# Two LSTM layers with a non-local attention block and feed-forward network

A Trainium2 kernel in raw Bass, and a series of changes to it. Each change is traced through the code, then its result is given.

The kernel runs two recurrent layers step by step over chunks of eight time steps. PE adds bias, input and recurrent products for the four gates in PSUM, ACT applies the sigmoids and tanhs, and DVE updates the cell state and writes each hidden state to `ring`, `h_hi` and `h_lo`. Attention products fill the gaps of layer 1 and of layer 2's first two chunks, and the feed-forward products fill the gaps of layer 2, where SP streams residual inputs in and finished chunks out. The gate banks have two halves, so the next chunk's columns are seeded by ACT and projected by PE while the current chunk is stepped through. Counting semaphores such as `h_ready`, `hi_ready`, `seeded`, `o_done`, `relu_done` and `y_copied` order all engines, including accesses that only share a PSUM bank.

## The inputs

The reference program's inputs, by name, type and shape:

~~~text
x: float32 [16, 128, 128]
cond_1024: float32 [16, 128]
L0_cond_Wx: float32 [128, 512]
L0_cond_Wh: float32 [128, 512]
L0_cond_b: float32 [512]
L0_attn_W_theta: float32 [32, 128]
L0_attn_W_phi: float32 [32, 128]
L0_attn_W_g: float32 [128, 128]
L0_cond2_Wx: float32 [128, 512]
L0_cond2_Wh: float32 [128, 512]
L0_cond2_b: float32 [512]
L0_ffn_W1: float32 [128, 512]
L0_ffn_b1: float32 [512]
L0_ffn_W2: float32 [512, 128]
L0_ffn_b2: float32 [128]
~~~

## The kernel

This version passes the check below. Parts that the changes do not touch are left out, as marked.

~~~python
import math
from contextlib import ExitStack
import concourse.bass as bass
from concourse import mybir
def build(nc, x, cond, l1_wx, l1_wh, l1_b, w_theta, w_phi, w_g,
          l2_wx, l2_wh, l2_b, f_w1, f_b1, f_w2, f_b2, out):
    f32 = mybir.dt.float32
    bf16 = mybir.dt.bfloat16
    f16 = mybir.dt.float16
    ALU = mybir.AluOpType
    ACT = mybir.ActivationFunctionType
    NB, T, D = x.shape
    H = D
    LAT = w_theta.shape[0]
    P = 128
    CH = P // NB
    NCH = T // CH
    ITER = NCH // 2
    STEPS = 2 * CH
    NJ = f_w1.shape[1] // P
    FILL1 = [0, 4, 1, 2, 1, 4, 2, 4]
    FILL2 = [2, 2, 1, 2, 2, 2, 3, 3]
    GI, GF, GO, GG = range(4)
    SEEDED = [GG, GI, GO]
    SC_OUT = 1.0 / math.sqrt(D)
    Z_UNIT = 2.0 ** 10
    W_LOW, W_HIGH = 2.0 ** 8, 2.0 ** 18
    i32 = mybir.dt.int32
    EXPONENT = 0x7F800000
    ctx = ExitStack()
    with ctx:
        def sb(name, shape, dt=f32):
            return ctx.enter_context(nc.sbuf_tensor(name, shape, dt))
        def ps(name):
            return ctx.enter_context(nc.psum_tensor(name, [P, 512], f32))
        def sem(name):
            return ctx.enter_context(nc.semaphore(name))
# ... lines 38 to 102 left out
        def shared_cols(p, g):
            if g == GO:
                return bankV[:, (2 + p) * P:(3 + p) * P]
            return (gbank if g == GG else ibank)[:, p * P:(p + 1) * P]
# ... lines 107 to 173 left out
        def gate_cols(g):
            return slice(g * H, (g + 1) * H)
        x_ctb = x.rearrange("b (c t) d -> c t b d", t=CH)
        out_tb = out.rearrange("b (c t) d -> c t b d", t=CH)
        def h_unit(layer):
            return scale[layer][:, 0:1]
        def w_unit(layer):
            return scale[layer][:, 1:2]
        def h_back(layer):
            return scale[layer][:, 2:3]
        def pair_back(layer):
            return scale[layer][:, 3:4]
        def part(layer, which, g):
            return wh_parts[layer][:, which, gate_cols(g)]
# ... lines 188 to 191 left out
        PARTS = [2 + 3, 3 + 2]
        SCALED = 10
        SET2 = 1 + 2 + 1
        def at(eng, value):
            return value if isinstance(value, int) else eng.snap(value)
        @block.sync
        def _(sp):
            sp.dma_start(x_rows[:, 0, :], x_ctb[0]).then_inc(rows_loaded[0], 16)
            sp.dma_start(cond_rows[:], cond).then_inc(cond_loaded, 16)
            sp.wait_ge(bias1_cleared, 1)
            sp.dma_start(bias[0][0:1, :], l1_b.unsqueeze(0)).then_inc(bias1_loaded, 16)
            sp.dma_start(x_rows[:, 1, :], x_ctb[1]).then_inc(rows_loaded[1], 16)
            sp.sem_inc(rows_moved[0], 32)
            sp.sem_inc(rows_moved[1], 16)
            def move_rows(c, slot):
                sp.wait_ge(rows_kept, c + 3 + (c == NCH - 1))
                sp.dma_start(rows_t[c * CH:(c + 1) * CH, :, :], rows[:, slot, :]).then_inc(rows_moved[slot], 16)
            for c in range(NCH):
                if c < NCH - 1:
                    sp.wait_ge(x_transposed, c + 1)
                    sp.dma_start(x_rows[:, c % 2, :], x_ctb[min(c + 2, NCH - 1)]).then_inc(rows_loaded[c % 2], 16)
                if c >= 1:
                    move_rows(c - 1, c % 2)
            move_rows(NCH - 1, 0)
            sp.sem_inc(y_stored[0], 16)
            sp.sem_inc(y_stored[1], 32)
            for slot in range(2):
                sp.sem_inc(xres_loaded[slot], 16)
                sp.sem_inc(xin_loaded[slot], 16)
            sp.wait_ge(x2_done, NB // 2)
            def bring(i, half):
                c = i * 2 + half
                sp.wait_ge(y_ready, c)
                sp.dma_start(xres[:, half:half + 1, :], x2T[:, bass.ds(c, 1), :]).then_inc(xres_loaded[half], 16)
                sp.wait_ge(x2_projected, c)
                sp.dma_start(xin[:, 1 - half:2 - half, :], x2T[:, bass.ds(c + 1, 1), :]
                             ).then_inc(xin_loaded[1 - half], 16)
            def store(c, slot, count):
                sp.wait_ge(y_copied, count + 1)
                sp.dma_start(out_tb[c], y_sb[:, slot, :]).then_inc(y_stored[slot], 16)
            sp.dma_start(xres[:, 1, :], x2T[:, 1, :]).then_inc(xres_loaded[1], 16)
            store(0, 0, 2)
            with sp.Fori(1, ITER) as i:
                bring(i, 0)
                c1 = sp.snap(i * 2 - 1)
                sp.wait_ge(y_copied, c1 + 3)
                sp.dma_start(out_tb[bass.ds(c1, 1)].rearrange("o t b d -> (o t) b d"), y_sb[:, 1, :]
                             ).then_inc(y_stored[1], 16)
                bring(i, 1)
                c2 = sp.snap(i * 2)
                sp.wait_ge(y_copied, c2 + 3)
                sp.dma_start(out_tb[bass.ds(c2, 1)].rearrange("o t b d -> (o t) b d"), y_sb[:, 0, :]
                             ).then_inc(y_stored[0], 16)
            store(NCH - 1, 1, NCH + 1)
            for slot in range(2):
                sp.wait_ge(y_stored[slot], 16 * (NCH // 2 + 1 + slot))
        @block.gpsimd
        def _(pool):
            nc.gpsimd.memset(ident[:], 0.0).then_inc(ident_ready, 1)
            pool.wait_ge(ident_ready, 1)
            nc.gpsimd.affine_select(out=ident[:], in_=ident[:], compare_op=ALU.not_equal, fill=1.0, base=0,
                                    pattern=[[-1, P]], channel_multiplier=1).then_inc(ident_ready, 1)
            nc.gpsimd.memset(wtp[:], 0.0).then_inc(wtp_cleared, 1)
            pool.wait_ge(wtp_cleared, 1)
            pool.dma_start(wtp[0:LAT, 0, :], w_theta).then_inc(attn_w_loaded, 16)
            pool.dma_start(wtp[0:LAT, 1, :], w_phi).then_inc(attn_w_loaded, 16)
            pool.dma_start(wg_rows[:], w_g).then_inc(attn_w_loaded, 16)
            nc.gpsimd.memset(bias[1][:], 0.0).then_inc(bias2_cleared, 1)
            pool.wait_ge(bias2_cleared, 1)
            pool.dma_start(bias[1][0:1, :], l2_b.unsqueeze(0)).then_inc(weights2_loaded, 16)
            pool.dma_start(wx[1][:], l2_wx).then_inc(weights2_loaded, 16)
            pool.dma_start(wh[1][:], l2_wh).then_inc(wh2_loaded, 16)
            pool.dma_start(w1[:], f_w1).then_inc(weights2_loaded, 16)
            pool.dma_start(w2[:], f_w2.rearrange("(j p) d -> p j d", p=P)).then_inc(weights2_loaded, 16)
            pool.dma_start(b1[:], f_b1.rearrange("(j p) -> p j", p=P),
                           allow_slow_non_contiguous=True).then_inc(weights2_loaded, 16)
            pool.dma_start(b2[:], f_b2.unsqueeze(0).broadcast_to([P, D])).then_inc(weights2_loaded, 16)
            nc.gpsimd.memset(x2T[:, NCH, :], 0.0).then_inc(set2_ready, 1)
            nc.gpsimd.memset(rows[:, 0, :], 0.0).then_inc(rows_cleared, 1)
        UP_BANKS = [bankU, gbank, fbank[0], cell]
        @block.tensor
        def _(pe):
            def gate_out(p, g):
                return fbank[p][:, 0:P] if g == GF else shared_cols(p, g)
            def step_out(p, t, g):
                return gate_out(p, g)[:, NB * t:NB * t + NB]
            def bias_gate(layer, p, g, start=False):
                return nc.tensor.matmul(gate_out(p, g), bias[layer][:, gate_cols(g)], ones[:],
                                        start=start or g == GF, stop=False, skip_group_check=True)
            def project_gate(layer, p, g, tile):
                return nc.tensor.matmul(gate_out(p, g), wx[layer][:, gate_cols(g)], tile,
                                        start=False, stop=False, skip_group_check=True)
            warm_four = warm_w[:].unsqueeze(1).broadcast_to([P, 4, P])
            warm_three = warm_w[:].unsqueeze(1).broadcast_to([P, 3, P])
            def keep_warm(n):
                for k in range(n):
                    nc.tensor.matmul(fbank[k % 2][:, :], warm_w[:], warm_four, start=True, stop=True)
            def fill(p, n):
                for _ in range(n):
                    nc.tensor.matmul(fbank[1 - p][:, P:4 * P], warm_w[:], warm_three, start=False, stop=True,
                                     skip_group_check=True)
            def initial(layer, g):
                return nc.tensor.matmul(step_out(0, 0, g), wh[layer][:, gate_cols(g)], h0[:], start=False,
                                        stop=True, skip_group_check=True)
            def top_product(layer, out, made=2):
                pe.wait_ge(scale_made[layer], made)
                nc.tensor.matmul(out, ones[:], w_diag[:], start=True, stop=True).then_inc(top_ready[layer], 1)
            def step(layer, s, count, o_parts=None, after_seeds={}, x2_read=None):
                p, t = s // CH, s % CH
                def passes(h, g, parts):
                    if h is h_hi and 0 in parts and g in after_seeds:
                        pe.wait_ge(seeded, after_seeds[g])
                    for part in parts:
                        last = nc.tensor.matmul(step_out(p, t, g), wh_parts[layer][:, part, gate_cols(g)],
                                                h[:, (s - 1) % STEPS, :],
                                                start=False, stop=True, skip_group_check=True)
                    return last
                pe.wait_ge(h_ready[layer], count)
                nc.tensor.matmul(step_out(p, t, GF), whf[layer][:], ring[:, (s - 1) % STEPS, :],
                                 start=False, stop=True, skip_group_check=True).then_inc(f_ready[layer], 1)
                pe.wait_ge(hi_ready[layer], count)
                passes(h_hi, GG, (0, 1))
                passes(h_hi, GI, (0,))
                pe.wait_ge(lo_ready[layer], count)
                passes(h_lo, GG, (0, 1)).then_inc(g_ready[layer], 1)
                passes(h_hi, GI, (1,))
                passes(h_lo, GI, (0, 1)).then_inc(i_ready[layer], 1)
                if o_parts:
                    pe.wait_ge(parts_ready[layer], o_parts)
                if x2_read:
                    pe.wait_ge(x2_first, x2_read)
                passes(h_hi, GO, (0, 1))
                passes(h_lo, GO, (0, 1)).then_inc(o_ready[layer], 1)
            first_two = hist[:, 0:2, :].rearrange("p c n -> p (c n)")
            pe.wait_ge(consts_ready, 1)
# ... lines 327 to 329 left out
            pe.wait_ge(rows_loaded[0], 16)
            nc.tensor.transpose(bankU[:, 0:P], x_rows[:, 0, :], ident[:]).then_inc(x_transposed, 1)
            fill(0, 1)
            pe.wait_ge(cond_loaded, 16)
# ... lines 334 to 344 left out
            pe.wait_ge(wx1_loaded, 16)
            project_gate(0, 0, GG, xT[:, 0, :]).then_inc(g_ready[0], 1)
            project_gate(0, 0, GI, xT[:, 0, :]).then_inc(i_ready[0], 1)
            nc.tensor.matmul(bankV[:, :], zeros[:, 0:P], warm_four, start=True, stop=True, skip_group_check=True)
            bias_gate(0, 0, GO)
            initial(0, GO)
            project_gate(0, 0, GO, xT[:, 0, :]).then_inc(o_ready[0], 1)
            bias_gate(0, 0, GF)
            project_gate(0, 0, GF, xT[:, 0, :]).then_inc(f_ready[0], 1)
            pe.wait_ge(attn_w_loaded, 48)
            nc.tensor.matmul(bankY[:, 0:P], wtp[:, 1, :], wtp[:, 0, :], start=True, stop=True)
# ... lines 356 to 361 left out
            def row_products(half, bank):
                nc.tensor.matmul(bank[:, 0:2 * D], ring[:, CH * half:CH * half + CH, :].rearrange("p t b -> p (t b)"),
                                 proj[:].rearrange("p a n -> p (a n)"), start=True, stop=True).then_inc(rows_ready, 1)
# ... lines 365 to 367 left out
            def early_attention(values, c0, q0, n):
                return nc.tensor.matmul(bankV[:, q0:q0 + n], values, scores[:, c0:c0 + n],
                                        start=False, stop=True, skip_group_check=True)
            def rhs(i, p):
                return xT[:, bass.ds(i * 2 + (p + 1), 1), :].rearrange("p c n -> p (c n)")
            def beside1(i, s, first=False, last=False):
                p, t = s // CH, s % CH
                if t == 0:
                    pe.wait_ge(rows_loaded[1 - p], i * 16 + 16 * (p + 1))
                    nc.tensor.transpose(bankU[:, 0:P], x_rows[:, 1 - p, :], ident[:]).then_inc(x_transposed, 1)
                if s == 2 and first:
                    pe.wait_ge(rows_kept, 1)
                    pe.sem_inc(rows_ready, 1)
                if t == 0 and not (first and s == 0):
                    pe.wait_ge(rows_kept, i * 2 + (p + 1))
                    row_products(1 - p, bankY)
                if t == 0:
                    if first and s == 0:
                        pe.wait_ge(scale_made[0], 3)
                    bias_gate(int(last), 1 - p, GF)
                if t == 2:
                    pe.wait_ge(xT_kept, i * 2 + (p + 2))
                    nc.tensor.matmul(bankU[:, 0:2 * P], proj_at[:], first_two, start=True, stop=True
                                     ).then_inc(queries_ready, 1)
                if t == 4:
                    pe.wait_ge(queries_kept, i * 2 + (p + 1))
                    pe.wait_ge(rows_kept, i * 2 + (p + 2))
                    score_products(0, ring[:, CH * (1 - p):CH * (2 - p), :].rearrange("p t b -> p (t b)"), 0, 2 * P
                                   ).then_inc(scores_ready, 1)
                if t == 2 and not last:
                    project_gate(0, 1 - p, GF, rhs(i, p))
                if first and s == 5:
                    pe.wait_ge(scale_made[1], 5)
                    pe.wait_ge(weights2_loaded, 96)
                    for k, g in enumerate(SEEDED):
                        nc.tensor.matmul(bankU[:, k * P:(k + 1) * P], bias[1][:, gate_cols(g)], ones[:],
                                         start=True, stop=True).then_inc(bias_spread, 1)
                else:
                    fill(p, FILL1[t])
                if last:
                    fill(p, {2: 1, 3: 1, 4: 1}.get(t, 0))
                    due = {3: (GG,), 5: (GI,), 7: (GO,)}
                elif first and p == 0:
                    due = {3: (GG,), 4: (GI,), 5: (GO,)}
                else:
                    due = {3: (GG, GI), 4: (GO,)}
                for g in due.get(t, ()):
                    pe.wait_ge(seeded, t - 2 if first and p == 0 else i * 6 + (3 * p + 3))
                    pe.wait_ge(o_done[0], i * STEPS + (s + 1))
                    if last:
                        initial(1, g)
                    else:
                        project_gate(0, 1 - p, g, rhs(i, p))
                if first and s < 3:
                    pe.wait_ge(o_done[0], s + 1)
                    bias_gate(0, 1, SEEDED[s]).then_inc(bias_spread, 1)
                if t == 6:
                    pe.wait_ge(scores_kept, i * 2 + (p + 1))
                    pe.wait_ge(o_done[0], i * STEPS + (s + 1))
                    early_attention(rows[:, p, D:2 * D], 0, 0, 2 * P)
            def seeds_before(c, t):
                return {1: {GG: c * 3 + 1, GI: c * 3 + 2}, 2: {GO: c * 3 + 3}}.get(t, {})
            for s in range(STEPS):
# ... lines 431 to 439 left out
                if s == 4:
                    top_product(1, bankU[:, 2 * P:3 * P], 4)
            with pe.Fori(1, ITER - 1) as i:
                for s in range(STEPS):
                    step(0, s, i * STEPS + s, after_seeds=seeds_before(i * 2 + s // CH, s % CH))
                    beside1(i, s)
            for s in range(STEPS):
                if s == CH - 1:
                    pe.wait_ge(set2_ready, SET2)
                step(0, s, (ITER - 1) * STEPS + s, after_seeds=seeds_before(NCH - 2 + s // CH, s % CH))
                beside1(ITER - 1, s, last=s >= CH)
            last_keys = ring[:, CH:STEPS, :].rearrange("p t b -> p (t b)")
            pe.wait_ge(h_ready[0], T)
            score_products(0, last_keys, 0, P).then_inc(scores_ready, 1)
            nc.tensor.matmul(bankU[:, D:2 * D], last_keys, proj[:, 1, :], start=True, stop=True
                             ).then_inc(rows_ready, 1)
            nc.tensor.matmul(fbank[1][:, 0:D], last_keys, proj[:, 0, :], start=True, stop=True).then_inc(rows_ready, 1)
            fill(1, 1)
            pe.wait_ge(rows_kept, NCH + 2)
            pe.wait_ge(scores_kept, NCH + 1)
            early_attention(rows[:, 0, D:2 * D], 0, 0, P).then_inc(early_attn_ready, 1)
            pe.wait_ge(rows_kept, NCH + 3)
            bias_gate(1, 1, GF)
            fill(1, 1)
            pe.wait_ge(x2_first, 1)
            project_gate(1, 0, GG, x2T[:, 0, :]).then_inc(g_ready[1], 1)
            project_gate(1, 0, GI, x2T[:, 0, :]).then_inc(i_ready[1], 1)
            project_gate(1, 0, GO, x2T[:, 0, :]).then_inc(o_ready[1], 1)
            project_gate(1, 0, GF, x2T[:, 0, :]).then_inc(f_ready[1], 1)
            pe.sem_inc(x2_projected, 1)
            pe.wait_ge(parts_ready[1], PARTS[1])
            def outer_pair(q):
                if q >= 1:
                    pe.wait_ge(p_kept, q)
                for k in range(2):
                    last = nc.tensor.matmul(bankU[:, P * k:P * k + P],
                                            rows_t[:, 2 * q + k, 0:D], rows_t[:, 2 * q + k, D:2 * D],
                                            start=True, stop=True)
                last.then_inc(outer_ready, 1)
            LATE = T - STEPS
            def attend_pair(q):
                pe.wait_ge(p_kept, q + 1)
                if q >= 1:
                    pe.wait_ge(x2_done, q)
                for k in range(2):
                    last = nc.tensor.matmul(bankY[:, LATE * k:LATE * k + LATE],
                                            p_batch[:, 2 * q + k, :],
                                            hist_late[:, 2 * q + k, :], start=True, stop=True)
                last.then_inc(late_attn_ready, 1)
            def ffn_up(half, j, bank=bankU):
                return nc.tensor.matmul(bank[:, P * j:P * j + P],
                                        w1[:, j * P:j * P + P],
                                        ring[:, CH * half:CH * half + CH, :].rearrange("p t b -> p (t b)"),
                                        start=True, stop=True)
            def ffn_down(j):
                return nc.tensor.matmul(bankY[:, 0:D], relu[:, j, :], w2[:, j, :], start=False, stop=(j == NJ - 1))
            def residual(x2):
                return nc.tensor.matmul(bankY[:, 0:D], x2, ident[:], start=True, stop=False)
            for s in range(STEPS):
                if s > 0:
                    step(1, s, s, x2_read=2 if s == 2 else None,
                         after_seeds={2: {GG: 3 * NCH + 1, GI: 3 * NCH + 2}, 3: {GO: 3 * NCH + 3},
                                      12: {GG: 3 * NCH + 4, GI: 3 * NCH + 5}, 13: {GO: 3 * NCH + 6}}.get(s, {}))
                if s == 0:
                    nc.tensor.matmul(bankU[:, 0:D], hist[:, 0, :], proj[:, 1, :], start=True, stop=True
                                     ).then_inc(rows0_ready, 1)
                    score_products(0, last_keys, P, P)
                    score_products(P, hist[:, 0, :], P, P).then_inc(scores_ready, 1)
                if s == 1:
                    pe.wait_ge(rows0_kept, 1)
                    pe.wait_ge(scores_kept, NCH + 2)
                    fill(0, 2)
                    pe.wait_ge(o_done[1], 2)
                    early_attention(rows[:, 0, D:2 * D], 0, P, P)
                    early_attention(rows0[:], P, P, P).then_inc(early_attn_ready, 1)
                if s == 2:
                    pe.wait_ge(rows_moved[1], 16 * (ITER + 1))
                    pe.wait_ge(rows_moved[0], 16 * (ITER + 2))
                if 2 <= s < 2 + NB // 2:
                    outer_pair(s - 2)
                if s == 3:
                    project_gate(1, 1, GF, x2T[:, 1, :])
                if 4 <= s < 4 + NB // 2:
                    attend_pair(s - 4)
                if s in (10, 11, 12):
                    if s == 10:
                        pe.wait_ge(p_kept, NB // 2)
                    for j in ((0,), (1,), (2, 3))[s - 10]:
                        last = ffn_up(0, j)
                    if s == 12:
                        last.then_inc(hidden_ready, 2)
                if s == 13:
                    bias_gate(1, 0, GF)
                    project_gate(1, 0, GF, x2T[:, 2, :])
                fill(s // CH, {2: 1, 12: 1, 13: 1, 14: 1, 15: 2}.get(s, 0))
                if s in (2, 3):
                    for g in ((GG,), (GI, GO))[s - 2]:
                        pe.wait_ge(seeded, 3 * NCH + 2 * s - 3)
                        pe.wait_ge(o_done[1], s + 1)
                        last = project_gate(1, 1, g, x2T[:, 1, :])
                    if s == 3:
                        last.then_inc(x2_projected, 1)
                if s == 12:
                    pe.wait_ge(x2_done, NB // 2)
                    pe.wait_ge(seeded, 3 * NCH + 5)
                    pe.wait_ge(o_done[1], 13)
                    project_gate(1, 0, GG, x2T[:, 2, :])
                    project_gate(1, 0, GI, x2T[:, 2, :])
                if s == 13:
                    pe.wait_ge(seeded, 3 * NCH + 6)
                    pe.wait_ge(o_done[1], 14)
                    project_gate(1, 0, GO, x2T[:, 2, :]).then_inc(x2_projected, 1)
                if s == 14:
                    residual(x2T[:, 0, :])
                    pe.wait_ge(relu_done, 4 + 2)
                    ffn_down(0)
                    ffn_down(1)
                if s == 15:
                    pe.wait_ge(relu_done, 4 + 4)
                    ffn_down(2)
                    ffn_down(3).then_inc(y_ready, 2)
            with pe.Fori(1, ITER) as i:
                for s in range(STEPS):
                    p, t = s // CH, s % CH
                    c = i * 2 + p
                    step(1, s, i * STEPS + s,
                         after_seeds={SEEDED[t - 1]: c * 3 + (3 * NCH + t)} if t in (1, 2, 3) else {})
                    if t == 0:
                        pe.wait_ge(y_copied, c + 1)
                        for j in range(2):
                            ffn_up(1 - p, j)
                    if t == 1:
                        for j in range(2, 4):
                            last = ffn_up(1 - p, j)
                        last.then_inc(hidden_ready, 1)
                    if t == 2:
                        pe.wait_ge(xres_loaded[1 - p], i * 16 + 16)
                        pe.wait_ge(y_copied, c + 1)
                        residual(xres[:, 1 - p, :])
                    if t == 4:
                        pe.wait_ge(relu_done, c * 4 + 2)
                        ffn_down(0)
                        ffn_down(1)
                    if t == 5:
                        pe.wait_ge(relu_done, c * 4 + 3)
                        ffn_down(2)
                        fill(p, FILL2[t])
                        pe.wait_ge(relu_done, c * 4 + 4)
                        ffn_down(3).then_inc(y_ready, 1)
                    if t == 2:
                        pe.wait_ge(xin_loaded[1 - p], i * 16 + 16)
                    if t == 2:
                        bias_gate(1, 1 - p, GF)
                        project_gate(1, 1 - p, GF, xin[:, 1 - p, :])
                    if t != 5:
                        fill(p, FILL2[t])
                    if t in (3, 6, 7):
                        pe.wait_ge(seeded, c * 3 + (3 * NCH + {3: 1, 6: 2, 7: 3}[t]))
                        pe.wait_ge(o_done[1], i * STEPS + (s + 1))
                        last = project_gate(1, 1 - p, {3: GG, 6: GI, 7: GO}[t], xin[:, 1 - p, :])
                        if t == 7:
                            last.then_inc(x2_projected, 1)
            pe.wait_ge(h_ready[1], T)
            for j in range(NJ):
                if j == NJ - 1:
                    pe.wait_ge(hi_ready[1], T)
                ffn_up(1, j, UP_BANKS[j]).then_inc(hidden_ready, 1)
            pe.wait_ge(xres_loaded[1], 16 * (ITER + 1))
            pe.wait_ge(y_copied, NCH + 1)
            residual(xres[:, 1, :])
            for j in range(NJ):
                if j % 2 == 0:
                    pe.wait_ge(relu_done, 4 * NCH + 1 + j // 2)
                else:
                    pe.wait_ge(relu_act_done, 1 + j // 2)
                last = ffn_down(j)
            last.then_inc(y_ready, 1)
        @block.scalar
        def _(act):
            act.dma_start(wh[0][:], l1_wh).then_inc(wh1_loaded, 16)
# ... lines 620 to 622 left out
            act.wait_ge(x_transposed, 1)
            nc.scalar.mul(xT[:, 0, :], bankU[:, 0:P], Z_UNIT).then_inc(xT_kept, 1)
            act.wait_ge(cond_transposed, 1)
            nc.scalar.mul(h0[:], bankY[:, 0:NB], Z_UNIT).then_inc(h0_kept, 1)
            def high_parts(layer):
                nc.scalar.mul(wh_parts[layer][:, 0, :], wh[layer][:], w_unit(layer)).then_inc(parts_ready[layer], 1)
# ... lines 629 to 636 left out
            def set_layer2(s):
# ... lines 638 to 647 left out
                if s == 14:
                    nc.scalar.mul(whf[1][:], wh[1][:, gate_cols(GF)], w_unit(1)).then_inc(parts_ready[1], 1)
                if s == 15:
                    nc.scalar.mul(w1[:], w1[:], h_back(1)).then_inc(set2_ready, 1)
            def step(layer, s, n, first=False, opening=False):
                p, t = s // CH, s % CH
                n1 = n + 1
                if opening:
                    act.sem_inc(f_done[layer], 1)
                else:
                    act.wait_ge(f_ready[layer], n1)
                    nc.scalar.activation(fgate[:], fbank[p][:, NB * t:NB * t + NB],
                                         ACT.Sigmoid, scale=1.0 / Z_UNIT).then_inc(f_done[layer], 1)
                if first:
                    act.wait_ge(scale_made[0], SCALED - 2)
                    high_parts(0)
                act.wait_ge(g_ready[layer], n1)
                nc.scalar.activation(g_slots, shared_cols(p, GG)[:, NB * t:NB * t + NB],
                                     ACT.Tanh, scale=1.0 / Z_UNIT).then_inc(scan_inputs[layer], 1)
                act.wait_ge(i_ready[layer], n1)
                nc.scalar.activation(i_slots, shared_cols(p, GI)[:, NB * t:NB * t + NB],
                                     ACT.Sigmoid, scale=1.0 / Z_UNIT).then_inc(scan_inputs[layer], 1)
                act.wait_ge(o_ready[layer], n1)
                nc.scalar.activation(ogate[:], shared_cols(p, GO)[:, NB * t:NB * t + NB],
                                     ACT.Sigmoid, scale=1.0 / Z_UNIT).then_inc(o_done[layer], 1)
                act.wait_ge(c_ready[layer], n1)
                nc.scalar.activation(tanhc, c_psum, ACT.Tanh).then_inc(h_inputs[layer], 1)
            def keep_rows(slot, i, c, bank=bankY):
                act.wait_ge(rows_moved[slot], i * 16 + 16)
                act.wait_ge(rows_ready, c + 1)
                nc.scalar.copy(rows[:, slot, :], bank[:, 0:2 * D]).then_inc(rows_kept, 1)
            def keep_seeds(k):
                act.wait_ge(bias_spread, k + 1)
                nc.scalar.copy(seeds[0][:, k, :], shared_cols(1, SEEDED[k])).then_inc(seeded, 1)
            def seed(layer, p, kinds):
                for k in kinds:
                    nc.scalar.copy(shared_cols(1 - p, SEEDED[k]), seeds[layer][:, k, :]).then_inc(seeded, 1)
            def beside1(i, s, first=False, last=False):
                p, t = s // CH, s % CH
                if first and s == 6:
                    act.wait_ge(bias_spread, 6)
                    nc.scalar.copy(seeds[1][:].rearrange("p k n -> p (k n)"), bankU[:, 0:3 * P]
                                   ).then_inc(seeds2_kept, 1)
                if t < 2 and not (first and s < 2):
                    seed(int(last), p, ((0, 1), (2,))[t])
                if t == 1:
                    c = at(act, i * 2 + (p + 1))
                    act.wait_ge(x_transposed, i * 2 + (p + 2))
                    nc.scalar.mul(xT[:, bass.ds(c, 1), :].rearrange("p c n -> p (c n)"),
                                  bankU[:, 0:P], Z_UNIT).then_inc(xT_kept, 1)
                if t == 2 and s == 2 and first:
                    act.wait_ge(rows_cleared, 1)
                    nc.scalar.copy(same_batch[:].rearrange("p (c n) -> p c n", c=2),
                                   bankY[:, 3 * P:4 * P].unsqueeze(1).broadcast_to([P, 2, P])).then_inc(rows_kept, 1)
                elif t == 2:
                    keep_rows(p, i, i * 2 + p)
                if t == 3:
                    act.wait_ge(queries_ready, i * 2 + (p + 1))
                    nc.scalar.copy(queries[:], bankU[:, 0:2 * P]).then_inc(queries_kept, 1)
                if first and 2 <= s <= 4:
                    keep_seeds(s - 2)
            for s in range(STEPS):
                step(0, s, s, first=s == 0, opening=s == 0)
                beside1(0, s, first=True)
                if s < 2:
                    keep_proj(s)
                set_layer2(s)
            with act.Fori(1, ITER - 1) as i:
                for s in range(STEPS):
                    step(0, s, i * STEPS + s)
                    beside1(i, s)
            for s in range(STEPS):
                step(0, s, (ITER - 1) * STEPS + s)
                beside1(ITER - 1, s, last=s >= CH)
            act.wait_ge(rows_ready, NCH + 1)
            act.wait_ge(rows_moved[0], ITER * 16 + 16)
            nc.scalar.copy(rows[:, 0, D:2 * D], bankU[:, D:2 * D]).then_inc(rows_kept, 1)
            act.wait_ge(rows_ready, NCH + 2)
            nc.scalar.copy(rows[:, 0, 0:D], fbank[1][:, 0:D]).then_inc(rows_kept, 1)
            for s in range(STEPS):
                step(1, s, s, opening=s == 0)
                if s == 0:
                    act.wait_ge(rows0_ready, 1)
                    nc.scalar.copy(rows0[:], bankU[:, 0:D]).then_inc(rows0_kept, 1)
                seed(1, s // CH, {1: (0, 1), 2: (2,), 11: (0, 1), 12: (2,)}.get(s, ()))
                if 2 <= s < 2 + NB // 2:
                    q = s - 2
                    act.wait_ge(outer_ready, q + 1)
                    nc.scalar.copy(p_batch[:, 2 * q:2 * q + 2, :].rearrange("p a n -> p (a n)"),
                                   bankU[:, 0:2 * D]).then_inc(p_kept, 1)
            with act.Fori(1, ITER) as i:
                for s in range(STEPS):
                    step(1, s, i * STEPS + s)
                    if s % CH < 3:
                        seed(1, s // CH, (s % CH,))
            for j in (1, 3):
                act.wait_ge(hidden_ready, NCH + 1 + j)
                nc.scalar.activation(relu[:, j, :], UP_BANKS[j][:, P * j:P * j + P], ACT.Relu,
                                     bias=b1[:, j:j + 1]).then_inc(relu_act_done, 1)
        @block.vector
        def _(dve):
# ... lines 749 to 807 left out
            rest_of_first(GG)
            def step(layer, s, n, first=False, opening=False):
                n1 = n + 1
                if not opening:
                    dve.wait_ge(f_done[layer], n1)
                    nc.vector.tensor_tensor(out=fc_slots, in0=fgate[:], in1=c_psum,
                                            op=ALU.mult).then_inc(scan_inputs[layer], 1)
                dve.wait_ge(scan_inputs[layer], n * 3 + 3)
                nc.vector.tensor_tensor_scan(out=c_scan, data0=scan_mul, data1=scan_add, initial=0.0,
                                             op0=ALU.mult, op1=ALU.add).then_inc(c_ready[layer], 1)
                if first:
                    rest_of_first(GI)
                dve.wait_ge(o_done[layer], n1)
                nc.vector.tensor_tensor(out=ogate_h[:], in0=ogate[:], in1=unit_fill[layer][:],
                                        op=ALU.mult).then_inc(h_inputs[layer], 1)
                dve.wait_ge(h_inputs[layer], n * 2 + 2)
                nc.vector.tensor_tensor(out=ring[:, s, :], in0=tanhc, in1=ogate_h[:],
                                        op=ALU.mult).then_inc(h_ready[layer], 1)
                nc.vector.tensor_tensor(out=h_hi[:, s, :], in0=tanhc, in1=ogate_h[:],
                                        op=ALU.mult).then_inc(hi_ready[layer], 1)
                dve.wait_ge(hi_ready[layer], n1)
                nc.vector.tensor_tensor(out=h_lo[:, s, :], in0=ring[:, s, :], in1=h_hi[:, s, :],
                                        op=ALU.subtract).then_inc(lo_ready[layer], 1)
                if first:
                    rest_of_first(GO)
            def keep_scores(n):
                nc.vector.tensor_tensor(out=scores[:, 0:n], in0=bankY[:, 2 * P:2 * P + n], in1=same_batch[:, 0:n],
                                        op=ALU.mult).then_inc(scores_kept, 1)
            def early_x2(c):
                dve.wait_ge(early_attn_ready, c + 1)
                nc.vector.scalar_tensor_tensor(out=x2T[:, c, :], in0=xT[:, c, :], scalar=1.0 / Z_UNIT,
                                               in1=bankV[:, P * c:P * c + P], op0=ALU.mult, op1=ALU.add
                                               ).then_inc(x2_first, 1)
            def beside1(i, s):
                p, t = s // CH, s % CH
                if t == 5:
                    dve.wait_ge(scores_ready, i * 2 + (p + 1))
                    keep_scores(2 * P)
                if t == CH - 1:
                    kept = ring[:, CH * p:CH * p + CH, :]
                    if isinstance(i, int):
                        out = hist[:, p, :].rearrange("p (t b) -> p t b", b=NB)
                    else:
                        out = hist_late[:, :, bass.ds(i * STEPS + (p * CH - STEPS), CH)].rearrange("p b t -> p t b")
                    nc.vector.tensor_copy(out, kept).then_inc(hist_done, 1)
# ... lines 853 to 892 left out
            def late_x2(q):
                dve.wait_ge(late_attn_ready, q + 1)
                nc.vector.scalar_tensor_tensor(out=late(x2T)[:, 2 * q:2 * q + 2],
                                               in0=late(xT)[:, 2 * q:2 * q + 2], scalar=1.0 / Z_UNIT,
                                               in1=bankY[:, 0:2 * (T - STEPS)].rearrange(
                                                   "p (b c t) -> p b c t", b=2, t=CH),
                                               op0=ALU.mult, op1=ALU.add).then_inc(x2_done, 1)
            def late(tile):
                return tile[:, 2:NCH, :].rearrange("p c (t b) -> p b c t", b=NB)
            dve.sem_inc(y_copied, 2)
            dve.sem_inc(relu_done, 4)
            def relu_block(j, bank=bankU):
                nc.vector.tensor_scalar(relu[:, j, :], bank[:, P * j:P * j + P],
                                        b1[:, j:j + 1], 0.0, ALU.add, ALU.max).then_inc(relu_done, 1)
            for s in range(STEPS):
                step(1, s, s, opening=s == 0)
                if s == 0:
                    dve.wait_ge(scores_ready, NCH + 2)
                    keep_scores(2 * P)
                if s == 1:
                    early_x2(1)
                if 4 <= s < 4 + NB // 2:
                    late_x2(s - 4)
                if s == 13:
                    dve.wait_ge(hidden_ready, 2)
                    relu_block(0)
                    relu_block(1)
                if s == 14:
                    relu_block(2)
                    relu_block(3)
                if s == 15:
                    dve.wait_ge(y_stored[0], 16)
                    dve.wait_ge(y_ready, 2)
                    nc.vector.tensor_tensor(out=y_sb[:, 0, :], in0=bankY[:, 0:D], in1=b2[:],
                                            op=ALU.add).then_inc(y_copied, 1)
            with dve.Fori(1, ITER) as i:
                for s in range(STEPS):
                    p, t = s // CH, s % CH
                    step(1, s, i * STEPS + s)
                    c = i * 2 + p
                    if t == 2:
                        dve.wait_ge(hidden_ready, c + 1)
                    if 2 <= t < 2 + NJ:
                        relu_block(t - 2)
                    if t == 6:
                        dve.wait_ge(y_stored[1 - p], i * 16 + 16)
                        dve.wait_ge(y_ready, c + 1)
                        nc.vector.tensor_tensor(out=y_sb[:, 1 - p, :], in0=bankY[:, 0:D], in1=b2[:],
                                                op=ALU.add).then_inc(y_copied, 1)
            dve.wait_ge(y_stored[1], 16 * ITER + 16)
            for j in (0, 2):
                dve.wait_ge(hidden_ready, NCH + 1 + j)
                relu_block(j, UP_BANKS[j])
            dve.wait_ge(y_ready, NCH + 1)
            nc.vector.tensor_tensor(out=y_sb[:, 1, :], in0=bankY[:, 0:D], in1=b2[:], op=ALU.add).then_inc(y_copied, 1)
_INS = ['x', 'cond_1024', 'L0_cond_Wx', 'L0_cond_Wh', 'L0_cond_b', 'L0_attn_W_theta', 'L0_attn_W_phi', 'L0_attn_W_g',
        'L0_cond2_Wx', 'L0_cond2_Wh', 'L0_cond2_b', 'L0_ffn_W1', 'L0_ffn_b1', 'L0_ffn_W2', 'L0_ffn_b2']
def kernel(**inputs):
    import numpy as _np
    import concourse.bacc as _bacc
    from concourse import mybir as _mybir
    from concourse.bass_utils import run_bass_kernel_spmd as _run
    nc = _bacc.Bacc("TRN2", target_bir_lowering=False, num_devices=1)
    arrays, args = {}, []
    for name in _INS:
        a = _np.ascontiguousarray(inputs[name])
        arrays[f"in_{name}_dram"] = a
        args.append(nc.dram_tensor(f"in_{name}_dram", a.shape, _mybir.dt.from_np(a.dtype), kind="ExternalInput").ap())
    x = inputs['x']
    out = nc.dram_tensor("out_0_dram", tuple(x.shape), _mybir.dt.float32, kind="ExternalOutput").ap()
# ... lines 963 to 966 left out
~~~

## The check

Each version is built for the chip and then run in the instruction-level simulator with its race detector on. The run must end, and the outputs must be finite and agree with the reference within bounds. A version can fail by a data race (a PSUM bank conflict among them), a semaphore race, a deadlock, NaN or inf, wrong values, a read of memory that it has not written, or a refusal by the build. The simulator fills memory that was never written with NaN and refuses most reads of bytes that still belong to an earlier tile.

## Change 1, to the kernel above

~~~diff
--- before.py
+++ after.py
@@ -684,7 +684,10 @@
                     nc.scalar.copy(shared_cols(1 - p, SEEDED[k]), seeds[layer][:, k, :]).then_inc(seeded, 1)
             def beside1(i, s, first=False, last=False):
                 p, t = s // CH, s % CH
-                if first and s == 6:
+                if first and s == 1:
+                    for k in range(3):
+                        keep_seeds(k)
+                if first and s == 7:
                     act.wait_ge(bias_spread, 6)
                     nc.scalar.copy(seeds[1][:].rearrange("p k n -> p (k n)"), bankU[:, 0:3 * P]
                                    ).then_inc(seeds2_kept, 1)
@@ -704,8 +707,6 @@
                 if t == 3:
                     act.wait_ge(queries_ready, i * 2 + (p + 1))
                     nc.scalar.copy(queries[:], bankU[:, 0:2 * P]).then_inc(queries_kept, 1)
-                if first and 2 <= s <= 4:
-                    keep_seeds(s - 2)
             for s in range(STEPS):
                 step(0, s, s, first=s == 0, opening=s == 0)
                 beside1(0, s, first=True)
@@ -719,8 +720,8 @@
             for s in range(STEPS):
                 step(0, s, (ITER - 1) * STEPS + s)
                 beside1(ITER - 1, s, last=s >= CH)
+            act.wait_ge(rows_moved[0], ITER * 16 + 16)
             act.wait_ge(rows_ready, NCH + 1)
-            act.wait_ge(rows_moved[0], ITER * 16 + 16)
             nc.scalar.copy(rows[:, 0, D:2 * D], bankU[:, D:2 * D]).then_inc(rows_kept, 1)
             act.wait_ge(rows_ready, NCH + 2)
             nc.scalar.copy(rows[:, 0, 0:D], fbank[1][:, 0:D]).then_inc(rows_kept, 1)
~~~

The change gathers the three `keep_seeds` calls at s == 1, moves the seeds[1] copy from s == 6 to s == 7, and swaps two waits after layer 1. Two things are to be checked: whether bankU keeps the three bias products until the seeds[1] copy has read them, and whether bias_spread can reach every count awaited at s == 1 before ACT runs its next step.

PE writes the three products into `bankU[:, k * P:(k + 1) * P]` at s == 5, and the copy now follows ACT's step 7. All of this lies past PE's step 5, so the calls at s == 1 are met first.

`bias_gate(0, 1, SEEDED[s])` stands behind `pe.wait_ge(o_done[0], s + 1)`, so `bias_spread` reaches 1, 2, 3 after ACT's steps 0, 1, 2. `keep_seeds(2)` at s == 1 awaits 3, PE awaits `o_done[0]` at 3, and ACT raises that in step 2, behind `keep_seeds(2)`. The circle is closed.

A race comes earlier. `keep_seeds(0)` needs only 1 and reads `gbank[:, P:2 * P]` directly after step 1's `tanhc`. Through DVE, that `tanhc` raises `hi_ready[0]` to 2, and PE's step 2 issues `passes(h_hi, GG, (0, 1))` into gbank. `seeded` cannot hold this pass: the removed lines first raised it after ACT's step 2, which needs the pass's `g_ready`. PE issues the pass before its wait for `o_done[0]` at 3, so read and write of one bank are unordered before anything hangs.

Verdict: it fails with a data race.

Result: the version failed with a data race.

~~~text
PsumBankConflict: PSUM bank conflict (core 0): PE WRITE(gbank) and the earlier Activation READ(gbank) both use PSUM bank 2, partitions 0-31, and nothing orders them: the earlier instruction is Activation instruction #18 and engine PE is only synchronized with Activation instructions through #17. Two engines may not access one 2048-byte PSUM bank within the same 32-partition quadrant at the same time, reads included and whether or not their bytes overlap (here partitions 0-127 on Activation and 0-127 on PE): the bank is one single-ported RAM per partition and the hardware does not arbitrate. On trn2 the NEFF runs to completion and NRT reports TRAINIUM_NC_ERROR_TYPE_PSUM_COLLISION (NRT_EXEC_COMPLETED_WITH_ERR, code 1004), a colliding read can return corrupted data and a colliding Activation or DVE write is mostly dropped; measured for every pairing of a PE write, an Activation read or write and a DVE read or write in one block, clean across quadrants and across banks. Order the two with a semaphore wait, or put them on different banks. (neuron-cc's scheduler fences such pairs, in a pass concourse does not run; Tile serializes the accesses to each PSUM bank.)
[cut]
~~~

## Change 2, to the kernel above

~~~diff
--- before.py
+++ after.py
@@ -913,11 +913,11 @@
                     early_x2(1)
                 if 4 <= s < 4 + NB // 2:
                     late_x2(s - 4)
-                if s == 13:
+                if s == 12:
                     dve.wait_ge(hidden_ready, 2)
                     relu_block(0)
                     relu_block(1)
-                if s == 14:
+                if s == 13:
                     relu_block(2)
                     relu_block(3)
                 if s == 15:
@@ -932,17 +932,20 @@
                     c = i * 2 + p
                     if t == 2:
                         dve.wait_ge(hidden_ready, c + 1)
-                    if 2 <= t < 2 + NJ:
-                        relu_block(t - 2)
+                        relu_block(0)
+                        relu_block(1)
+                    if t == 3:
+                        relu_block(2)
+                        relu_block(3)
                     if t == 6:
                         dve.wait_ge(y_stored[1 - p], i * 16 + 16)
                         dve.wait_ge(y_ready, c + 1)
                         nc.vector.tensor_tensor(out=y_sb[:, 1 - p, :], in0=bankY[:, 0:D], in1=b2[:],
                                                 op=ALU.add).then_inc(y_copied, 1)
-            dve.wait_ge(y_stored[1], 16 * ITER + 16)
             for j in (0, 2):
                 dve.wait_ge(hidden_ready, NCH + 1 + j)
                 relu_block(j, UP_BANKS[j])
+            dve.wait_ge(y_stored[1], 16 * ITER + 16)
             dve.wait_ge(y_ready, NCH + 1)
             nc.vector.tensor_tensor(out=y_sb[:, 1, :], in0=bankY[:, 0:D], in1=b2[:], op=ALU.add).then_inc(y_copied, 1)
 _INS = ['x', 'cond_1024', 'L0_cond_Wx', 'L0_cond_Wh', 'L0_cond_b', 'L0_attn_W_theta', 'L0_attn_W_phi', 'L0_attn_W_g',
~~~

The change runs the `relu_block` calls in pairs at earlier steps, and in the tail moves the y_stored[1] wait below the last two of them. Two things are to be checked: whether hidden_ready reaches the awaited count at s == 12 only after all four bankU blocks are written, and whether each `relu_block` overwrites relu only after the previous chunk's `ffn_down` has read it.

PE issues `ffn_up(0, j)` for j = 0 at s == 10, 1 at s == 11, and 2 and 3 at s == 12; only the last carries `last.then_inc(hidden_ready, 2)`. The Trainium skill's page "TensorE: Matmul & The Clock Gate" has matmuls complete in program order, so the count 2 means that all four blocks are written. PE reaches them without needing DVE's step 12, so the wait at s == 12 ends. The next `ffn_up` into bankU waits for `y_copied` at 3, which DVE raises at s == 15, after all four reads.

The `ffn_down(3)` issued while chunk c is stepped brings `y_ready` to c + 1, and DVE waits for that at t == 6 before adding b2. The next chunk's `relu_block` calls at t == 2 and t == 3 come later on DVE, so the older relu values have been read. For the first trip, the wait for `y_ready` at 2 stands at s == 15. `hidden_ready` at c + 1 comes from t == 1, after all four products.

In the tail, the `y_stored[1]` wait guards `y_sb[:, 1, :]` and still precedes its only write there.

Verdict: it passes the check.

Result: the version passed the check.

## Change 3, to the kernel above

~~~diff
--- before.py
+++ after.py
@@ -268,7 +268,7 @@
             pool.dma_start(b2[:], f_b2.unsqueeze(0).broadcast_to([P, D])).then_inc(weights2_loaded, 16)
             nc.gpsimd.memset(x2T[:, NCH, :], 0.0).then_inc(set2_ready, 1)
             nc.gpsimd.memset(rows[:, 0, :], 0.0).then_inc(rows_cleared, 1)
-        UP_BANKS = [bankU, gbank, fbank[0], cell]
+        UP_BANKS = [bankU, cell, gbank, fbank[0]]
         @block.tensor
         def _(pe):
             def gate_out(p, g):
@@ -601,8 +601,6 @@
                             last.then_inc(x2_projected, 1)
             pe.wait_ge(h_ready[1], T)
             for j in range(NJ):
-                if j == NJ - 1:
-                    pe.wait_ge(hi_ready[1], T)
                 ffn_up(1, j, UP_BANKS[j]).then_inc(hidden_ready, 1)
             pe.wait_ge(xres_loaded[1], 16 * (ITER + 1))
             pe.wait_ge(y_copied, NCH + 1)
~~~

The change reorders UP_BANKS so that cell serves j == 1, gbank j == 2 and fbank[0] j == 3, and drops the tail's hi_ready[1] wait. Two things are to be checked: whether h_ready[1] at T means that every engine has finished with cell before `ffn_up` writes it, and whether ACT and DVE still take each relu block from the bank `ffn_up` filled.

DVE's last step issues the `ring` product, which raises `h_ready[1]` to T, and then the `h_hi` product, which raises `hi_ready[1]` to T. Both take `in0=tanhc`. Its definition is left out, but the removed wait for `hi_ready[1]` stood before the call into `cell`, the fourth entry of the old list, which shows that the `h_hi` product reads `cell`. ACT's write of `tanhc` came before both, through `h_inputs`.

PE's tail now has only `pe.wait_ge(h_ready[1], T)` before its four `ffn_up` calls. That covers the first product and not the second. The call for j == 0 writes bankU and the call for j == 1 writes `cell[:, P:2 * P]`; the one between wait and write takes time but waits for nothing. So DVE may still be reading `cell` for `h_hi`. Whatever columns the two use, the Trainium skill's page "PSUM — Partial Sum Buffer" counts conflicts by bank and quadrant and names a hardware error for this pair.

DVE takes j = 0 and 2 and ACT takes 1 and 3, each from `UP_BANKS[j]` after `hidden_ready` at NCH + 1 + j. PE indexes the same list, so this pairing holds. The unordered accesses to `cell` decide.

Verdict: it fails with a data race.

Result: the version failed with a data race.

~~~text
PsumBankConflict: PSUM bank conflict (core 0): PE WRITE(cell) and the earlier DVE READ(cell) both use PSUM bank 4, partitions 0-31, and nothing orders them: the earlier instruction is DVE instruction #1692 and engine PE is only synchronized with DVE instructions through #1691. Two engines may not access one 2048-byte PSUM bank within the same 32-partition quadrant at the same time, reads included and whether or not their bytes overlap (here partitions 0-127 on DVE and 0-127 on PE): the bank is one single-ported RAM per partition and the hardware does not arbitrate. On trn2 the NEFF runs to completion and NRT reports TRAINIUM_NC_ERROR_TYPE_PSUM_COLLISION (NRT_EXEC_COMPLETED_WITH_ERR, code 1004), a colliding read can return corrupted data and a colliding Activation or DVE write is mostly dropped; measured for every pairing of a PE write, an Activation read or write and a DVE read or write in one block, clean across quadrants and across banks. Order the two with a semaphore wait, or put them on different banks. (neuron-cc's scheduler fences such pairs, in a pass concourse does not run; Tile serializes the accesses to each PSUM bank.)
[cut]
~~~
